# Early fixed- and register-addressed loads of the dispatch buffer on the sync queue at the end of the attention pipeline, with the matching semaphore counts

A Trainium2 kernel in raw Bass, reviewed for correctness before it was run.

## The reference

~~~python
import numpy as np
import jax
import jax.numpy as jnp
def _softmax(x, axis=-1):
    return jax.nn.softmax(x, axis=axis)
def _gelu(x):
    return jax.nn.gelu(x, approximate=True)
def _silu(x):
    return jax.nn.silu(x)
def _sigmoid(x):
    return jax.nn.sigmoid(x)
def _layernorm(x, axis=-1, eps=1e-05):
    m = jnp.mean(x, axis=axis, keepdims=True)
    v = jnp.var(x, axis=axis, keepdims=True)
    return (x - m) / jnp.sqrt(v + eps)
def _scatter_add(tgt, idx, src, axis=0):
    return tgt.at[idx].add(src)
def _segment_sum(src, seg, n):
    return jax.ops.segment_sum(src, seg, n)
kernel_name = 'mk_seq_preln_d1_jaxref_r8_f6f91c'
def setup_inputs(seed: int=0):
    np.random.seed(seed)
    _w = jnp.asarray
    def _L0_attn_setup():
        import jax, jax.numpy as jnp
        import numpy as np
        NUM_HEAD = 16
        D_Q = 64
        D_KV = 64
        ROPE_BASE = 10000.0
        def _cos_sin(seq_len, dim):
            pos = jnp.arange(seq_len, dtype=jnp.float32)[:, None]
            ids = jnp.arange(dim // 2, dtype=jnp.float32)
            theta = ROPE_BASE ** (-2.0 * ids) / (dim // 2)
            r = pos * theta[None, :]
            return (jnp.cos(r), jnp.sin(r))
        def _rope(x, cos, sin):
            b, s, d = x.shape
            xv = x.reshape(b, s, d // 2, 2)
            x0, x1 = (xv[..., 0], xv[..., 1])
            out = jnp.stack([x0 * cos - x1 * sin, x1 * cos + x0 * sin], axis=-1)
            return out.reshape(b, s, d)
        key = jax.random.key(seed)
        ks = jax.random.split(key, 10)
        d_model, d_q, d_kv = (128, D_Q, D_KV)
        b, s = (2, 256)
        w = lambda k, i, o: jax.random.normal(k, (i, o), dtype=jnp.float32) * 0.02
        return {'x': jax.random.normal(ks[0], (b, s, d_model), dtype=jnp.float32), 'Wd_q_w': w(ks[1], d_model, d_q), 'Wd_q_b': jnp.zeros((d_q,), jnp.float32), 'Wu_q_w': w(ks[2], d_q, d_model), 'Wu_q_b': jnp.zeros((d_model,), jnp.float32), 'Wq_r_w': w(ks[3], d_q, d_model), 'Wq_r_b': jnp.zeros((d_model,), jnp.float32), 'Wk_r_w': w(ks[4], d_model, d_model), 'Wk_r_b': jnp.zeros((d_model,), jnp.float32), 'Wd_kv_w': w(ks[5], d_model, d_kv), 'Wd_kv_b': jnp.zeros((d_kv,), jnp.float32), 'Wu_k_w': w(ks[6], d_kv, d_model), 'Wu_k_b': jnp.zeros((d_model,), jnp.float32), 'Wu_v_w': w(ks[7], d_kv, d_model), 'Wu_v_b': jnp.zeros((d_model,), jnp.float32), 'Wo_w': w(ks[8], d_model, d_model), 'Wo_b': jnp.zeros((d_model,), jnp.float32)}
    _L0_attn_in = _L0_attn_setup()
    def _L0_ffn_setup():
        import jax, jax.numpy as jnp
        import numpy as np
        B, S, D_MODEL, D_FF, N_EXPERTS, TOP_K = (4, 128, 128, 512, 24, 2)
        key = jax.random.key(seed)
        ks = jax.random.split(key, 7)
        sd = 1.0 / np.sqrt(D_MODEL)
        sf = 1.0 / np.sqrt(D_FF)
        return {'x': jax.random.normal(ks[0], (B, S, D_MODEL), jnp.float32), 'gate_w': jax.random.uniform(ks[1], (D_MODEL, N_EXPERTS), jnp.float32, -sd, sd), 'gate_b': jax.random.uniform(ks[2], (N_EXPERTS,), jnp.float32, -sd, sd), 'w1': jax.random.uniform(ks[3], (N_EXPERTS, D_MODEL, D_FF), jnp.float32, -sd, sd), 'b1': jax.random.uniform(ks[4], (N_EXPERTS, D_FF), jnp.float32, -sd, sd), 'w2': jax.random.uniform(ks[5], (N_EXPERTS, D_FF, D_MODEL), jnp.float32, -sf, sf), 'b2': jax.random.uniform(ks[6], (N_EXPERTS, D_MODEL), jnp.float32, -sf, sf)}
    _L0_ffn_in = _L0_ffn_setup()
    _d = {'L0_attn_x': _L0_attn_in['x'], 'L0_attn_Wd_q_w': _L0_attn_in['Wd_q_w'], 'L0_attn_Wd_q_b': _L0_attn_in['Wd_q_b'], 'L0_attn_Wu_q_w': _L0_attn_in['Wu_q_w'], 'L0_attn_Wu_q_b': _L0_attn_in['Wu_q_b'], 'L0_attn_Wq_r_w': _L0_attn_in['Wq_r_w'], 'L0_attn_Wq_r_b': _L0_attn_in['Wq_r_b'], 'L0_attn_Wk_r_w': _L0_attn_in['Wk_r_w'], 'L0_attn_Wk_r_b': _L0_attn_in['Wk_r_b'], 'L0_attn_Wd_kv_w': _L0_attn_in['Wd_kv_w'], 'L0_attn_Wd_kv_b': _L0_attn_in['Wd_kv_b'], 'L0_attn_Wu_k_w': _L0_attn_in['Wu_k_w'], 'L0_attn_Wu_k_b': _L0_attn_in['Wu_k_b'], 'L0_attn_Wu_v_w': _L0_attn_in['Wu_v_w'], 'L0_attn_Wu_v_b': _L0_attn_in['Wu_v_b'], 'L0_attn_Wo_w': _L0_attn_in['Wo_w'], 'L0_attn_Wo_b': _L0_attn_in['Wo_b'], 'L0_ffn_gate_w': _L0_ffn_in['gate_w'], 'L0_ffn_gate_b': _L0_ffn_in['gate_b'], 'L0_ffn_w1': _L0_ffn_in['w1'], 'L0_ffn_b1': _L0_ffn_in['b1'], 'L0_ffn_w2': _L0_ffn_in['w2'], 'L0_ffn_b2': _L0_ffn_in['b2']}
    _x0 = _d['L0_attn_x']
    _d['L0_attn_x'] = jax.random.normal(jax.random.fold_in(jax.random.key(seed), 1), (16, 256, 128), dtype=_x0.dtype)
    del _x0
    return _d
def reference(L0_attn_x, L0_attn_Wd_q_w, L0_attn_Wd_q_b, L0_attn_Wu_q_w, L0_attn_Wu_q_b, L0_attn_Wq_r_w, L0_attn_Wq_r_b, L0_attn_Wk_r_w, L0_attn_Wk_r_b, L0_attn_Wd_kv_w, L0_attn_Wd_kv_b, L0_attn_Wu_k_w, L0_attn_Wu_k_b, L0_attn_Wu_v_w, L0_attn_Wu_v_b, L0_attn_Wo_w, L0_attn_Wo_b, L0_ffn_gate_w, L0_ffn_gate_b, L0_ffn_w1, L0_ffn_b1, L0_ffn_w2, L0_ffn_b2):
    def _L0_attn_ref(x, Wd_q_w, Wd_q_b, Wu_q_w, Wu_q_b, Wq_r_w, Wq_r_b, Wk_r_w, Wk_r_b, Wd_kv_w, Wd_kv_b, Wu_k_w, Wu_k_b, Wu_v_w, Wu_v_b, Wo_w, Wo_b):
        import jax, jax.numpy as jnp
        import numpy as np
        NUM_HEAD = 16
        D_Q = 64
        D_KV = 64
        ROPE_BASE = 10000.0
        def _cos_sin(seq_len, dim):
            pos = jnp.arange(seq_len, dtype=jnp.float32)[:, None]
            ids = jnp.arange(dim // 2, dtype=jnp.float32)
            theta = ROPE_BASE ** (-2.0 * ids) / (dim // 2)
            r = pos * theta[None, :]
            return (jnp.cos(r), jnp.sin(r))
        def _rope(x, cos, sin):
            b, s, d = x.shape
            xv = x.reshape(b, s, d // 2, 2)
            x0, x1 = (xv[..., 0], xv[..., 1])
            out = jnp.stack([x0 * cos - x1 * sin, x1 * cos + x0 * sin], axis=-1)
            return out.reshape(b, s, d)
        b, s, d_model = x.shape
        h = NUM_HEAD
        hd = d_model // h
        scale = jnp.sqrt(jnp.float32(h + D_KV + D_Q))
        def heads(t):
            return t.reshape(b, s, h, hd).transpose(0, 2, 1, 3)
        cos, sin = _cos_sin(s, d_model)
        ct_q = x @ Wd_q_w + Wd_q_b
        qt_c = heads(ct_q @ Wu_q_w + Wu_q_b)
        qt_r = heads(_rope(ct_q @ Wq_r_w + Wq_r_b, cos, sin))
        query = qt_c + qt_r
        ct_kv = x @ Wd_kv_w + Wd_kv_b
        kt_c = heads(ct_kv @ Wu_k_w + Wu_k_b)
        kt_r = heads(_rope(x @ Wk_r_w + Wk_r_b, cos, sin))
        key = kt_c + kt_r
        value = heads(ct_kv @ Wu_v_w + Wu_v_b)
        attn = jnp.einsum('bhqd,bhkd->bhqk', query, key) / scale
        attn = jax.nn.softmax(attn, axis=-1)
        out = jnp.einsum('bhqk,bhkd->bhqd', attn, value)
        out = out.transpose(0, 2, 1, 3).reshape(b, s, d_model)
        return out @ Wo_w + Wo_b
    def _L0_ffn_ref(x, gate_w, gate_b, w1, b1, w2, b2):
        import jax, jax.numpy as jnp
        import numpy as np
        B, S, D_MODEL, D_FF, N_EXPERTS, TOP_K = (4, 128, 128, 512, 24, 2)
        b, s, d = x.shape
        xt = x.reshape(-1, d)
        t = xt.shape[0]
        scores = xt @ gate_w + gate_b
        topv, topi = jax.lax.top_k(scores, TOP_K)
        gates = jax.nn.softmax(topv, axis=-1)
        cw = jnp.zeros((t, N_EXPERTS), x.dtype).at[jnp.arange(t)[:, None], topi].add(gates)
        out = jnp.zeros_like(xt)
        for e in range(N_EXPERTS):
            h = jax.nn.gelu(xt @ w1[e] + b1[e], approximate=False)
            y = h @ w2[e] + b2[e]
            out = out + cw[:, e:e + 1] * y
        return out.reshape(b, s, d)
    x = L0_attn_x
    x = x + _L0_attn_ref(_layernorm(x, axis=-1), L0_attn_Wd_q_w, L0_attn_Wd_q_b, L0_attn_Wu_q_w, L0_attn_Wu_q_b, L0_attn_Wq_r_w, L0_attn_Wq_r_b, L0_attn_Wk_r_w, L0_attn_Wk_r_b, L0_attn_Wd_kv_w, L0_attn_Wd_kv_b, L0_attn_Wu_k_w, L0_attn_Wu_k_b, L0_attn_Wu_v_w, L0_attn_Wu_v_b, L0_attn_Wo_w, L0_attn_Wo_b)
    x = x + _L0_ffn_ref(_layernorm(x, axis=-1), L0_ffn_gate_w, L0_ffn_gate_b, L0_ffn_w1, L0_ffn_b1, L0_ffn_w2, L0_ffn_b2)
    return x
_drawn_inputs = setup_inputs
def setup_inputs(seed=0):
    import zlib
    import numpy as np
    out = dict(_drawn_inputs(seed))
    spreads = {'L0_attn_Wd_q_b': (0.0, 0.8),
     'L0_attn_Wu_q_b': (0.0, 0.8),
     'L0_attn_Wq_r_b': (0.0, 0.8),
     'L0_attn_Wk_r_b': (0.0, 0.8),
     'L0_attn_Wd_kv_b': (0.0, 0.768),
     'L0_attn_Wu_k_b': (0.0, 0.8),
     'L0_attn_Wu_v_b': (0.0, 0.1),
     'L0_attn_Wo_b': (0.0, 0.1)}
    factors = {'L0_attn_Wd_q_w': 8.0,
     'L0_attn_Wu_q_w': 8.0,
     'L0_attn_Wq_r_w': 8.0,
     'L0_attn_Wk_r_w': 8.0,
     'L0_attn_Wd_kv_w': 8.0,
     'L0_attn_Wu_k_w': 8.0,
     'L0_attn_Wu_v_w': 6.039,
     'L0_ffn_b1': 4.377,
     'L0_ffn_b2': 3.14}
    for name, (base, spread) in spreads.items():
        noise = np.random.default_rng([zlib.crc32(name.encode()), seed]).standard_normal(out[name].shape)
        drawn = base * np.exp(spread * noise) if base else spread * noise
        out[name] = jnp.asarray(drawn.astype(out[name].dtype))
    for name, factor in factors.items():
        out[name] = (out[name] * factor).astype(out[name].dtype)
    return out
~~~

## The kernel before

This version passed the check below.

Parts that the change does not touch are left out, as marked.

~~~python
from contextlib import ExitStack
import numpy as np
import concourse.bass as bass
from concourse import mybir
F32 = mybir.dt.float32
BF16 = mybir.dt.bfloat16
U32 = mybir.dt.uint32
I32 = mybir.dt.int32
ALU = mybir.AluOpType
ACT = mybir.ActivationFunctionType
AX = mybir.AxisListType
P = 128
NB, S, D = 16, 256, 128
H, HD = 16, 8
DQ = 64
NE, DF, TOPK = 24, 512, 2
FC = DF // P
QT = S // P
T = NB * S
NT = T // P
NG = 4
NQ = H // NG
NP = 3
VW = 32
KR = NP * NP * HD
SCALE = float(H + 2 * DQ) ** -0.5
EPS = 1e-5
REG = T + P
ROWW = D + 4
TILES = (TOPK * T + NE * (P - 1)) // P
UNROLL, SLOTS = 8, 8
TILES = -(-TILES // UNROLL) * UNROLL
CHUNK = 4
PADR = 16
PADDED, PLAN = 4, 17
C_ID, C_TRI, C_ONE = 0, P, 2 * P
C_COS = 3 * P
C_SIN = C_COS + 2 * S
C_EXP = C_SIN + 2 * S
C_BASE = C_EXP + NE
C_PART = C_BASE + NE
C_PAD = C_PART + 1
C_OWN = C_PAD + 1
C_STEP = C_OWN + 2 * NE
NCONST = C_STEP + 2
W_D = 0
W_U = W_D + P
W_KR = W_U + 5 * P
W_O = W_KR + 2 * P
W_G = W_O + P
W_B1 = W_G + NE
W_B = W_B1 + NE * FC
NW = W_B + 8
R_O, R_G = 0, P
NR = R_G + NE
# ... lines 56 to 59 left out
def shape_constants():
# ... lines 61 to 75 left out
    c[:, C_EXP:C_EXP + NE] = np.arange(NE)
    c[:, C_BASE:C_BASE + NE] = np.arange(NE) * REG
    c[:, C_PART] = p
    c[:, C_PAD] = TOPK * T
    for i in range(2):
        n = i * P + p
        own, left = n * PADR // P, n - NE * P // PADR
        c[:, C_OWN + i * NE:C_OWN + (i + 1) * NE] = ROWW * (own[:, None] == np.arange(NE))
        c[:, C_STEP + i] = ROWW * np.where(left < 0, n * PADR % P, NE * REG + PADR * left)
    return c
def result_rows():
    p, t, k = np.ogrid[0:P, 0:NT, 0:TOPK]
    return (TOPK * (P * t + p) + k).astype(np.uint32).reshape(P, NT * TOPK)
def build(nc, x_in, w_in, r_in, b2_in, w1_in, w2_in, c_in, rows_in, out):
    with ExitStack() as ctx:
        def sb(name, shape, dt=F32):
            return ctx.enter_context(nc.sbuf_tensor(name, shape, dt))
        def ps(name, shape):
            return ctx.enter_context(nc.psum_tensor(name, shape, F32))
        def sem(name):
            return ctx.enter_context(nc.semaphore(name))
        dispatched = nc.dram_tensor("dispatched", ((NE + 1) * REG, ROWW), F32, kind="Internal").ap()
        weighed_out = nc.dram_tensor("weighed_out", (2, P, S), F32, kind="Internal").ap()
        inverse_out = nc.dram_tensor("inverse_out", (H, S), F32, kind="Internal").ap()
        parts_out = nc.dram_tensor("parts_out", (2, NP, D * S), BF16, kind="Internal").ap()
        results = nc.dram_tensor("results", (TOPK * T, D), F32, kind="Internal").ap()
# ... lines 102 to 157 left out
        count = sb("count", [P, 3, NE])
        counti = sb("counti", [P, NE], I32)
        past = sb("past", [P, 2, NE])
        place_ = sb("place_", [P, 4])
# ... lines 162 to 168 left out
        gtmp = sb("gtmp", [P, 2, NT])
        tin = [sb(f"tin{i}", [P, ROWW]) for i in range(SLOTS)]
        ridx = [sb(f"ridx{i}", [P, 1], U32) for i in range(SLOTS)]
        tT = [turn1[:, 0:P], turn2[:, 0:P]]
# ... lines 173 to 186 left out
        def own_columns(i, first, n):
            v = vm[i][:, :, :, :]
            return bass.AP(tensor=v.tensor, offset=v.offset + first,
                           ap=[v.ap[0], [2 * VW, QT * H // 2], [VW + VW // 2, 2], [1, n]])
        ident = consts[:, C_ID:C_ID + P]
        mturn = pm[0:NP * NG, 0:S]
        IN_USE = 2 * H * S // DF
        SPREAD = 16 * (NP + 1)
        HALF = H // 2
        ld_x0, ld_id, ld_c, ld_w, ld_x, ld_r, ld_w1, ld_b2, ld_w2 = (sem(n) for n in (
            "ld_x0", "ld_id", "ld_c", "ld_w", "ld_x", "ld_r", "ld_w1", "ld_b2", "ld_w2"))
        set_v, set_p, bias_st = sem("set_v"), sem("set_p"), sem("bias_st")
        id_done = sem("id_done")
        pad_st = sem("pad_st")
# ... lines 201 to 222 left out
        gate_st, gexp_done = sem("gate_st"), sem("gexp_done")
        tile_in = [sem(f"tile_in{i}") for i in range(SLOTS)]
        tile_out = [sem(f"tile_out{i}") for i in range(SLOTS)]
        tT_full, tT_done, ridx_done, w1_done = sem("tT_full"), sem("tT_done"), sem("ridx_done"), sem("w1_done")
# ... lines 227 to 234 left out
        def known_count(eng, value):
            return value if isinstance(value, int) else eng.compute_val(value)
        def wait_apart(eng, s, value):
            if isinstance(value, int):
# ... lines 239 to 263 left out
        class Tile:
            def __init__(self, turn, k, ahead):
                self.n = turn * UNROLL + (k + ahead)
                self.round, self.slot = turn * (UNROLL // SLOTS) + (k + ahead) // SLOTS, (k + ahead) % SLOTS
                self.pair = self.slot % 2
                self.real = not isinstance(self.n, int) or 0 <= self.n < TILES
        def expert_of(eng, tile):
            return eng.value_load(table[0:1, 0, bass.ds(tile.n, 1)], min_val=0, max_val=NE - 1)
        class Held:
            def __init__(self, b):
# ... lines 274 to 276 left out
        def leading(b, s, q):
            return (b, s, q + 3) if q < 1 else (b + 1, 1 - s, q - 1)
        def turning(b, s, q):
            return (b, s, q + 2) if q < 2 else (b + 1, 1 - s, q - 2)
        def leads(held, q):
            return held.attend if q < 1 else held.lead
        def turns(held, q):
            return held.attend if q < 2 else held.lead
        block = ctx.enter_context(nc.Block())
        @block.sync
        def _(sp):
# ... lines 288 to 340 left out
                sp.dma_start(inverse_out.rearrange("n (k w) -> n k w", k=HD), few[:, :]).then_inc(inv_out, 16)
            def load_weighed(b):
                stores, used = known_count(sp, (b + 1) * 16), known_count(sp, b)
                wait(sp, weighed_st, stores)
                wait(sp, wo_full, used)
                sp.dma_start(outT[:, :], weighed_rows()[:, S:(HD + 1) * S]).then_inc(nums_in, 16)
                wait(sp, inv_out, stores)
                wait(sp, norm_st, used)
                sp.dma_start(sums[:, :], inverse_out[:, None, :].broadcast_to([H, HD, S])).then_inc(sums_in, 16)
            def step(b, s):
                held = Held(b)
                known = isinstance(b, int)
                if held.lead and not (known and b == 0):
                    spread_rows(b + 1, 1 - s, 1)
                if held.weigh:
                    store_weighed(b - 1)
                if held.attend:
                    add_maxima(*turning(b, s, 0))
                if held.weigh:
                    load_few(b - 1)
                if held.project and not (known and b < 2):
                    e = (b - 2) * (NE // (NB - 4))
                    sp.dma_start(w1[:, bass.ds(e, NE // (NB - 4)), 0:DF], w1v[:, bass.ds(e, NE // (NB - 4)), :]).then_inc(ld_w1, 16)
                if known and b < 2:
                    e = slice(b * NE // 2, (b + 1) * NE // 2)
                    sp.dma_start(w1[:, e, DF:DF + D], b2_in.partition_broadcast(P).rearrange("p (e d) -> p e d", e=NE)[:, e, :]
                                 ).then_inc(ld_b2, 16)
                if known and NB - 4 <= b < NB:
                    n = (NE - IN_USE) // 4
                    e = IN_USE + n * (b - (NB - 4))
                    sp.dma_start(w2[:, e:e + n, :, :], w2v[:, e:e + n, :, :]).then_inc(ld_w2, 16)
                if held.attend:
                    add_maxima(*turning(b, s, 1))
                if held.weigh:
                    store_inverse(b - 1)
                if held.project:
                    store_parts(b + 2)
                if held.lead:
                    add_maxima(*turning(b, s, 2))
                if held.weigh:
                    load_weighed(b - 1)
                if known and b == NB:
                    second_weights(0, IN_USE)
                if held.project:
                    spread_rows(b + 2, s, 0)
                if held.lead:
                    add_maxima(*turning(b, s, 3))
            def second_weights(first, last):
                sp.wait_ge(s2_full, NB * H)
                for e in range(first, last, 4):
                    sp.dma_start(w2[:, e:e + 4, :, :], w2v[:, e:e + 4, :, :]).then_inc(ld_w2, 16)
            sp.wait_ge(neg_st, 2)
            store_parts(0)
            for half in range(2):
                spread_rows(0, 0, half)
            store_parts(1)
            add_maxima(0, 0, 0)
            spread_rows(1, 1, 0)
            add_maxima(0, 0, 1)
            spread_rows(1, 1, 1)
            pipeline(sp, step)
            sp.wait_ge(table_done, 1)
            sp.wait_ge(sent, QT * TOPK * 16 * NB)
            sp.wait_ge(pads_out, 32)
            def step(turn, k):
                t = Tile(turn, k, 0)
                if not t.real:
                    return
                first = sp.value_load(table[0:1, 1, bass.ds(t.n, 1)], min_val=0, max_val=NE * REG)
                wait(sp, ridx_done, t.n - (SLOTS - 1))
                sp.dma_start(tin[t.slot][:, :], dispatched[bass.ds(first, P), :]).then_inc(tile_in[t.slot], 16)
            tile_pipeline(sp, step)
            for u in range(SLOTS):
                sp.wait_ge(tile_out[u], 16 * (TILES // SLOTS))
            sp.wait_ge(w1_done, TILES)
            rv = results.rearrange("(t p k) d -> p t (k d)", p=P, k=TOPK)
            for c in range(NT // CHUNK):
                sp.dma_start(chunk(c).rearrange("p t k d -> p t (k d)"), rv[:, c * CHUNK:(c + 1) * CHUNK, :]).then_inc(back[c], 16)
            ov = out.rearrange("p (t d) -> p t d", t=NT)
            for c in range(NT // CHUNK):
                sp.wait_ge(final[c % 2], c // 2 + 1)
                sp.dma_start(ov[:, c * CHUNK:(c + 1) * CHUNK, :], x_all[:, c * CHUNK:(c + 1) * CHUNK, :]).then_inc(stored, 16)
            sp.wait_ge(stored, 16 * (NT // CHUNK))
        @block.tensor
        def _(pe):
            def pass1(m, s, h):
                if h % HALF == 0:
# ... lines 428 to 503 left out
            def rank(b):
                wait(pe, chosen_done, b + 1)
                wait(pe, x2_done, min(b + 2, NB) if isinstance(b, int) else b + 2)
                w = QT * NE
                nc.tensor.matmul(pa[:, 0:w], tri16[:, :], chosen[:, :, :].rearrange("p t e -> p (t e)"),
# ... lines 509 to 534 left out
                            wait(pe, r2_done, b + 3)
                            plain(b + 2, pb)
                        elif h == 6:
                            wait(pe, qk_done, b + 3)
                            values(b + 2)
                    if held.prepare:
                        if h == 8:
                            x_turned(b + 3)
                        elif h == 10:
                            compress(b + 3)
                        elif h == 13:
                            wait(pe, ct_done, b + 4)
                            rotary(b + 3, 0, r1_full, pb)
                    if held.mix:
                        if h == 4:
                            project_out(b - 2)
                        elif h == 12:
                            x2_turned(b - 2, s)
                        elif h == 14:
                            gate(b - 2)
                    if held.route and h == 8:
                        rank(b - 3)
            pe.wait_ge(ld_id, 16)
            pe.wait_ge(ld_w, 32)
            for m in range(2):
                x_turned(m)
                compress(m)
                pe.wait_ge(ct_done, m + 1)
                wait(pe, r1_done, m)
                rotary(m, 0, r1_full, lead_banks[0])
                wait(pe, r2_done, m)
                rotary(m, 1, r2_full, lead_banks[1])
                wait(pe, qk_done, m)
                plain(m, lead_banks[2])
                values(m)
            pe.wait_ge(bias_st, 5)
            out_bias()
            pe.wait_ge(obias_st, 1)
            x_turned(2)
            compress(2)
            pe.wait_ge(ct_done, 3)
            pe.wait_ge(r1_done, 2)
            rotary(2, 0, r1_full, pb)
            pe.wait_ge(set_v, 8)
            pe.wait_ge(id_done, 1)
            for h in range(NG):
                pass1(0, 0, h)
            for j in range(2):
                for g in range(NG):
                    pass1(0, 0, NG * (j + 1) + g)
                turn_max(0, 0, j)
            pe.wait_ge(qk_done, 2)
            pipeline(pe, step)
            pe.wait_ge(plan_st, PLAN)
            pe.wait_ge(rank_done, NB + 1)
            for i in range(2):
                mm = nc.tensor.transpose(pa[0:1, i * P:(i + 1) * P], place_[:, i:i + 1], ident)
            mm.then_inc(table_full, 1)
            pe.wait_ge(table_done, 1)
            pe.wait_ge(ld_w2, 16 * (4 + IN_USE // 4))
            def turn_tile(t):
                wait(pe, tile_in[t.slot], (t.round + 1) * 16)
                nc.tensor.transpose(tps[t.pair][:, 0:P], tin[t.slot][:, 0:D], ident).then_inc(tT_full, 1)
            def hidden(t):
                wait(pe, tT_done, t.n + 1)
                for c in range(FC):
                    mm = nc.tensor.matmul(hps[t.pair][:, :, :].rearrange("p a s -> p (a s)")[:, c * P:(c + 1) * P],
                                          w1s[t.slot % 4][:, c * P:(c + 1) * P], tT[t.pair], start=True, stop=True)
                mm.then_inc(h_full, 1)
            def result(t, e):
                wait(pe, gelu_done, t.n + 1)
                wait(pe, y_done, t.n - 1)
                for c in range(FC):
                    mm = nc.tensor.matmul(yps[t.pair][:, 0, 0:D], hT[t.pair][:, c, :],
                                          w2[:, bass.ds(e, 1), c, :].rearrange("p o d -> p (o d)"), start=(c == 0), stop=(c == FC - 1))
                mm.then_inc(y_full, 1)
            def tile_step(turn, k):
                after, now, before = Tile(turn, k, 1), Tile(turn, k, 0), Tile(turn, k, -1)
                if before.real:
                    e = expert_of(pe, before)
                if after.real:
                    turn_tile(after)
                if now.real:
                    hidden(now)
                if before.real:
                    result(before, e)
            turn_tile(Tile(0, 0, 0))
            tile_pipeline(pe, tile_step)
        @block.scalar
        def _(act):
            def exponents(b, h):
                if h % NG == 0:
                    wait(act, pv_full, b * H + (h - NG))
                wait(act, s2_full, b * H + (h + 1))
                nc.scalar.activation(pr[h // NG % 2][:, h % NG, :, :], s2[h % 2][:, :, :], ACT.Exp,
                                     scale=SCALE).then_inc(exp_done, 1)
            def take_maxima(m, j):
                wait(act, mt_full, m * NQ + (j + 1))
                if j < 2:
                    wait(act, max_in[j + 2], m * 16)
                else:
                    wait(act, max_in[j - 2], (m + 1) * 16)
                nc.scalar.copy(mrow[j % 2][:, :], mturn).then_inc(mt_done, 1)
            def first_part(b):
                wait(act, qk_done, b + 1)
# ... lines 640 to 658 left out
            def normalise_x(b, t):
                if isinstance(b, int) and b < 5:
                    act.wait_ge(shift1_st, 6)
                wait_apart(act, xT_full, b)
                last = nc.scalar.activation(xn[:, t, :], x_all[:, bass.ds(b * QT + t, 1), :].rearrange("p o d -> p (o d)"),
                                            ACT.Identity, bias=shift1[:, bass.ds(b * QT + t, 1)],
                                            scale=rstd1[:, bass.ds(b * QT + t, 1)])
                if t == QT - 1:
                    last.then_inc(xn_done, 1)
            def normalise_rows(b, s, t):
                if t == 0:
                    wait_apart(act, sent, (b - 1) * (QT * TOPK * 16))
                wait_apart(act, shift_st, (b + 1) * 2)
                last = nc.scalar.activation(pay[s][:, t, :, 0:D], x_all[:, bass.ds(b * QT + t, 1), :].broadcast_to([P, TOPK, D]),
                                            ACT.Identity, bias=shift2[:, t:t + 1], scale=rstd2[:, t:t + 1])
                if t == QT - 1:
# ... lines 675 to 727 left out
            def tile_step(turn, k):
# ... lines 729 to 733 left out
                for c in range(FC):
                    last = nc.scalar.activation(hT[t.pair][:, c, :], hps[t.pair][:, :, :].rearrange("p a s -> p (a s)")[:, c * P:(c + 1) * P],
                                                ACT.Gelu, bias=wts[:, bass.ds(e * FC + (W_B1 + c), 1)])
                last.then_inc(gelu_done, 1)
            tile_pipeline(act, tile_step)
# ... lines 739 to 747 left out
        def _(dve):
# ... lines 749 to 760 left out
            def normalise_x(b):
                dve.wait_ge(rstd1_st, 2 if b < 2 else 4)
                wait(dve, xT_full, b)
                for t in range(QT):
                    last = nc.vector.tensor_scalar(xn[:, t, :], x_all[:, bass.ds(b * QT + t, 1), :].rearrange("p o d -> p (o d)"),
                                                   mv1[:, bass.ds(b * QT + t, 1), 0:1].rearrange("p o d -> p (o d)"),
                                                   rstd1[:, bass.ds(b * QT + t, 1)], ALU.subtract, ALU.mult)
                last.then_inc(xn_done, 1)
            def take_rotary(b, full, turn, col, done, free, bank):
# ... lines 770 to 786 left out
            def take_out(b):
                wait(dve, wo_full, b + 1)
                wait(dve, xb_done, b + 1)
                xs = x_all[:, bass.ds(b * QT, QT), :]
                nc.vector.tensor_tensor(xs, pa[:, 0:S].rearrange("p (t d) -> p t d", t=QT), xs, ALU.add).then_inc(x2_done, 1)
            def row_stats(b):
                wait_apart(dve, x2_done, b + 1)
                for t in range(QT):
                    nc.vector.bn_stats(st2[:, t, :], x_all[:, bass.ds(b * QT + t, 1), :].rearrange("p o d -> p (o d)")).then_inc(ln2_st, 1)
            def row_means(b):
                wait_apart(dve, ln2_st, b * 2 * QT + QT)
                for t in range(QT):
                    nc.vector.bn_aggr(mv2[:, t, :], st2[:, t, :]).then_inc(ln2_st, 1)
            TOP = 7
# ... lines 801 to 808 left out
            def best_experts(b):
                wait_apart(dve, top_st, b * TOP + 2)
                for t in range(QT):
                    nc.vector.max_index(arg8[:, t, :], top8[:, t, :], sc[:, t, :]).then_inc(top_st, 1)
                nc.vector.tensor_copy(top_all[:, bass.ds(b * QT, QT), :], top8[:, :, 0:TOPK]).then_inc(top_st, 1)
            def expert_numbers(b):
                wait(dve, top_st, b * TOP + 5)
# ... lines 816 to 825 left out
            POS = 3
# ... lines 827 to 853 left out
                        if h == 1:
                            take_rotary(b + 2, r2_full, turn2, C_SIN, r2_done, False, pb)
                        elif h == 4:
                            take_qk(b + 2, pb)
                    if held.prepare and h == 14:
                        take_rotary(b + 3, r1_full, turn1, C_COS, r1_done, True, pb)
                    if held.weigh and h == 10:
                        invert_sums(b - 1)
                    if held.mix:
                        if h == 3:
                            normalise_out(b - 2)
                        elif h == 5:
                            take_out(b - 2)
                        elif h == 6:
                            row_stats(b - 2)
                        elif h == 7:
                            row_means(b - 2)
                        elif h == 15:
                            gate_scores(b - 2)
                    if held.route:
                        if h == 0:
                            best_scores(b - 3)
                        elif h == 2:
                            best_experts(b - 3)
                        elif h == 3:
                            expert_numbers(b - 3)
                        elif h == 5:
                            mark(b - 3)
                        elif h == 6:
                            mark_tokens(b - 3)
                        elif h == 9:
                            next_rows(b - 3, 1 - s)
                        elif h == 10:
                            choose_rows(b - 3, 1 - s)
                        elif h == 11:
                            sum_rows(b - 3)
                        elif h == 12:
                            place(b - 3)
            links = [0]
            def link(ins):
                links[0] += 1
                ins.then_inc(plan_st, 1)
                dve.wait_ge(plan_st, links[0])
            nc.vector.memset(vm[0][:, :, :, :], 0.0).then_inc(set_v, 1)
            nc.vector.memset(pay[0][:, :, :, D:ROWW], 0.0).then_inc(set_v, 1)
            nc.vector.memset(pay[1][:, :, :, D:ROWW], 0.0).then_inc(set_v, 1)
            dve.wait_ge(ld_x0, 16)
            stats_x(0, 2 * QT)
            dve.wait_ge(set_v, 1)
            nc.vector.memset(own_columns(0, 0, 1), 1.0).then_inc(set_v, 1)
            normalise_x(0)
            nc.vector.memset(vm[1][:, :, :, :], 0.0).then_inc(set_v, 1)
            dve.wait_ge(ld_c, 16)
            nc.vector.tensor_copy(tri16[:, :], consts[:, C_TRI:C_TRI + P]).then_inc(set_v, 1)
            nc.vector.tensor_copy(one16[:, :], consts[:, C_ONE:C_ONE + P]).then_inc(set_v, 1)
            nc.vector.tensor_copy(rk[1][:, QT, :], consts[:, C_BASE:C_BASE + NE]).then_inc(rank_done, 1)
            dve.wait_ge(set_v, 5)
            nc.vector.memset(own_columns(1, 0, 1), 1.0).then_inc(set_v, 1)
            dve.wait_ge(ld_w, 32)
            for i in range(2):
                c = W_B + 1 + 3 * i
                nc.vector.tensor_scalar(biasqk[:, i, :], consts[:, C_COS:C_COS + S], wts[:, c + 1:c + 2], wts[:, c:c + 1],
                                        ALU.mult, ALU.add).then_inc(bias_st, 1)
            dve.wait_ge(bias_st, 2)
            for i in range(2):
                c = W_B + 1 + 3 * i
                nc.vector.scalar_tensor_tensor(biasqk[:, i, :], consts[:, C_SIN:C_SIN + S], wts[:, c + 2:c + 3],
                                               biasqk[:, i, :], ALU.mult, ALU.add).then_inc(bias_st, 1)
            nc.vector.tensor_copy(sums[:, 0:D], wts[:, W_B + 7:W_B + 8].broadcast_to([P, D])).then_inc(bias_st, 1)
            take_rotary(0, r1_full, turn1, C_COS, r1_done, True, lead_banks[0])
            normalise_x(1)
            take_rotary(0, r2_full, turn2, C_SIN, r2_done, False, lead_banks[1])
            dve.wait_ge(ld_x, 32)
            stats_x(2 * QT, 4 * QT)
            take_qk(0, lead_banks[2])
            stats_x(4 * QT, 10 * QT)
            take_rotary(1, r1_full, turn1, C_COS, r1_done, True, lead_banks[0])
            take_rotary(1, r2_full, turn2, C_SIN, r2_done, False, lead_banks[1])
            take_qk(1, lead_banks[2])
            normalise_x(2)
            dve.wait_ge(ld_r, 16)
            dve.wait_ge(obias_full, 1)
            nc.vector.tensor_tensor(brow[:, R_O:R_O + D], pb[:, 0:D], brow[:, R_O:R_O + D], ALU.add).then_inc(obias_st, 1)
            take_rotary(2, r1_full, turn1, C_COS, r1_done, True, pb)
            for j in range(NQ - 1):
                for g in range(NG):
                    maximum(0, 0, j, g)
            pipeline(dve, step)
            after = rk[(NB - 1) % 2][:, QT, :]
            dve.wait_ge(rank_done, NB + 1)
            link(nc.vector.tensor_tensor(own_ends[:, :, :], after[:, None, :].broadcast_to([P, 2, NE]),
                                         consts[:, C_OWN:C_OWN + 2 * NE].rearrange("p (i e) -> p i e", i=2), ALU.mult))
            link(nc.vector.tensor_reduce(firsts[:, 0, :], own_ends[:, :, :], AX.X, ALU.add))
            link(nc.vector.tensor_tensor(firsts[:, 1, :], firsts[:, 0, :], consts[:, C_STEP:C_STEP + 2], ALU.add))
            link(nc.vector.tensor_copy(pad_rows[:, :], firsts[:, 1, :]))
            link(nc.vector.tensor_tensor(count[:, 0, :], after, consts[:, C_BASE:C_BASE + NE], ALU.subtract))
            link(nc.vector.tensor_scalar(counti[:, :], count[:, 0, :], float(P - 1), None, ALU.add))
            link(nc.vector.tensor_scalar(counti[:, :], counti[:, :], 7, None, ALU.arith_shift_right))
            link(nc.vector.tensor_copy(count[:, 1, :], counti[:, :]))
            link(nc.vector.tensor_tensor_scan(count[:, 2, :], consts[:, C_ONE:C_ONE + NE], count[:, 1, :], 0.0, ALU.mult, ALU.add))
            part = consts[:, C_PART:C_PART + 1]
# ... lines 955 to 958 left out
            link(nc.vector.tensor_tensor(place_[:, 3:4], part, place_[:, 3:4], ALU.subtract))
            link(nc.vector.tensor_scalar(place_[:, 2:3], place_[:, 2:3], float(REG), None, ALU.mult))
            link(nc.vector.scalar_tensor_tensor(place_[:, 1:2], place_[:, 3:4], float(P), place_[:, 2:3], ALU.mult, ALU.add))
            link(nc.vector.tensor_scalar(place_[:, 1:2], place_[:, 1:2], float(NE * REG), None, ALU.min))
            assert links[0] == PLAN
            dve.wait_ge(table_full, 1)
# ... lines 965 to 967 left out
            def take_tile(t):
                wait(dve, tT_full, t.n + 1)
                nc.vector.tensor_copy(tT[t.pair], tps[t.pair][:, 0:P]).then_inc(tT_done, 1)
                wait(dve, tile_out[t.slot], t.round * 16)
                nc.vector.tensor_copy(ridx[t.slot][:, :], tin[t.slot][:, D:D + 1].bitcast(U32)).then_inc(ridx_done, 1)
            def take_weights(t, e):
                wait(dve, y_done, t.n - 3)
                nc.vector.tensor_copy(w1s[t.slot % 4], w1[:, bass.ds(e, 1), :].rearrange("p o f -> p (o f)")).then_inc(w1_done, 1)
            def take_result(t):
                wait(dve, y_full, t.n + 1)
                nc.vector.tensor_tensor(yo[t.slot], yps[t.pair][:, 0, 0:D], w1s[t.slot % 4][:, DF:DF + D], ALU.add).then_inc(y_done, 1)
            def tile_step(turn, k):
                later, after, before = Tile(turn, k, 2), Tile(turn, k, 1), Tile(turn, k, -1)
# ... lines 981 to 1013 left out
        def _(pool):
# ... lines 1015 to 1049 left out
            def add_out_bias(b):
                wait_apart(pool, xn_done, b + 1)
                xs = x_all[:, bass.ds(b * QT, QT), :]
                nc.gpsimd.tensor_tensor(xs, xs, brow[:, None, R_O:R_O + D].broadcast_to([P, QT, D]), ALU.add).then_inc(xb_done, 1)
            def add_biases(b):
# ... lines 1055 to 1070 left out
            def send(b, s, t):
                if t == 0:
                    wait_apart(pool, sent, (b - 1) * (QT * TOPK * 16))
                    nc.gpsimd.tensor_copy(pay[s][:, :, :, D].bitcast(U32),
                                          rows[:, bass.ds(b * QT, QT), :]).then_inc(idx_done, 1)
                    wait(pool, idx_done, b + 1)
                    wait_apart(pool, pos_st, (b + 1) * 3)
                    wait_apart(pool, xn2_done, b + 1)
                for k in range(TOPK):
                    n = t * TOPK + k
                    nc.gpsimd.indirect_dma_start(
                        dispatched, bass.IndirectOffsetOnAxis(ap=pos[:, n:n + 1], axis=0),
                        pay[s][:, t, k, :], None).then_inc(sent, 16)
            def send_padding():
                pool.wait_ge(plan_st, PADDED)
                pool.wait_ge(pad_st, 2)
                windows = dispatched.rearrange("r (w o) -> (r w) o", o=1)
                for i in range(2):
                    nc.gpsimd.indirect_dma_start(
                        windows, bass.IndirectOffsetOnAxis(ap=pad_rows[:, i:i + 1], axis=0),
                        padt.rearrange("p k w -> p (k w)"), None).then_inc(pads_out, 16)
            def make_padding():
# ... lines 1093 to 1098 left out
            def step(b, s):
                held = Held(b)
                if isinstance(b, int) and b == 1:
                    deviation_x(10 * QT, NT, 6)
                if held.attend:
                    split_maxima(*turning(b, s, 0)[::2])
                if held.project:
                    sum_turns(b + 2)
                if held.lead:
                    give_values(b + 1, 1 - s)
                if held.send:
                    send(b - 4, s, 1)
                if held.attend:
                    split_maxima(*turning(b, s, 1)[::2])
                if held.project:
                    leave(b + 2)
                    add_out_bias(b + 2)
                if held.lead:
                    split_maxima(*turning(b, s, 2)[::2])
                if held.mix:
                    deviation_rows(b - 2)
                if held.project:
                    third_part(b + 2)
                if held.lead:
                    split_maxima(*turning(b, s, 3)[::2])
                if held.route:
                    send(b - 3, 1 - s, 0)
                if held.prepare:
                    add_biases(b + 3)
                if isinstance(b, int) and b == NB - 1:
                    make_padding()
            def minus_one(i):
                nc.gpsimd.memset(spread[64:96, i, 1, :, :].rearrange("p h s -> p (h s)"), -1.0).then_inc(neg_st, 1)
            nc.gpsimd.memset(powers[:, 0, :], -0.5).then_inc(set_p, 1)
            nc.gpsimd.memset(powers[:, 1, :], EPS).then_inc(set_p, 1)
            nc.gpsimd.memset(powers[:, 2, :], -1.0).then_inc(set_p, 1)
            pool.wait_ge(set_p, 3)
            minus_one(0)
            pool.wait_ge(neg_st, 1)
            deviation_x(0, 2 * QT, 0)
            pool.wait_ge(shift1_st, 2)
            minus_one(1)
            pool.wait_ge(neg_st, 2)
            pool.wait_ge(set_v, 8)
            pool.wait_ge(ld_r, 16)
            pool.wait_ge(bias_st, 4)
            for m in range(2):
                add_biases(m)
                sum_turns(m)
                if m == 0:
                    deviation_x(2 * QT, 4 * QT, 2)
                leave(m)
                third_part(m)
                if m == 0:
                    give_values(0, 0)
            deviation_x(4 * QT, 10 * QT, 4)
            add_biases(2)
            pool.wait_ge(obias_st, 1)
            for m in range(2):
                add_out_bias(m)
            for j in range(2):
                split_maxima(0, j)
            pool.wait_ge(ld_x, 32)
            pipeline(pool, step)
            send_padding()
            def tile_step(turn, k):
                t = Tile(turn, k, -1)
                if not t.real:
                    return
                wait_apart(pool, y_done, t.n + 1)
                nc.gpsimd.indirect_dma_start(results, bass.IndirectOffsetOnAxis(ap=ridx[t.slot][:, 0:1], axis=0),
                                             yo[t.slot], None, bounds_check=TOPK * T - 1,
                                             oob_is_err=False).then_inc(tile_out[t.slot], 16)
            tile_pipeline(pool, tile_step)
            for c in range(0, NT // CHUNK, 2):
                pool.wait_ge(summed, c + 1)
                xs = x_all[:, c * CHUNK:(c + 1) * CHUNK, :]
                nc.gpsimd.tensor_tensor(xs, xs, chunk(c)[:, :, 0, :], ALU.add).then_inc(final[0], 1)
def kernel(**inputs):
    import concourse.bacc as bacc
    from concourse.bass_utils import run_bass_kernel_spmd
    a = {k.split("_", 1)[1]: np.ascontiguousarray(v) for k, v in inputs.items()}
    x = a["attn_x"].reshape(NT, P, D).transpose(1, 0, 2).reshape(P, NT * D)
    def turned(w):
        return w.reshape(*w.shape[:-1], D // 2, 2)[..., ::-1].reshape(w.shape)
    def col(v):
        return v.reshape(-1, 1)
# ... lines 1186 to 1203 left out
    aps = [nc.dram_tensor("in_" + k, v.shape, mybir.dt.from_np(v.dtype), kind="ExternalInput").ap() for k, v in arrays.items()]
    out = nc.dram_tensor("out", (P, NT * D), F32, kind="ExternalOutput").ap()
# ... lines 1206 to 1210 left out
~~~

## The change

The change exercises the path that the expert phase uses before that phase starts: one plain load and one load with a register-held row, both from `dispatched` into `tin[0]`. They are issued by the sync engine at step `b == NB`, while the other engines finish mixing and routing. The row register comes from `counti`, which is zeroed at the start so that its value is known. The two loads add 32 to `tile_in[0]` and the memset adds 1 to `set_v`, and the waits on both semaphores are moved to match.

~~~diff
--- before.py
+++ after.py
@@ -380,8 +380,14 @@
                 if held.weigh:
                     load_weighed(b - 1)
                 if known and b == NB:
                     second_weights(0, IN_USE)
+                    sp.dma_start(tin[0][:, :], dispatched[bass.ds(0, P), :]).then_inc(tile_in[0], 16)
+                    sp.wait_ge(tile_in[0], 16)
+                    sp.wait_ge(set_v, 9)
+                    e0 = sp.value_load(counti[0:1, bass.ds(0, 1)], min_val=0, max_val=NE * REG)
+                    sp.dma_start(tin[0][:, :], dispatched[bass.ds(e0, P), :]).then_inc(tile_in[0], 16)
+                    sp.wait_ge(tile_in[0], 32)
                 if held.project:
                     spread_rows(b + 2, s, 0)
                 if held.lead:
                     add_maxima(*turning(b, s, 3))
@@ -574,9 +580,9 @@
             compress(2)
             pe.wait_ge(ct_done, 3)
             pe.wait_ge(r1_done, 2)
             rotary(2, 0, r1_full, pb)
-            pe.wait_ge(set_v, 8)
+            pe.wait_ge(set_v, 9)
             pe.wait_ge(id_done, 1)
             for h in range(NG):
                 pass1(0, 0, h)
             for j in range(2):
@@ -592,9 +598,9 @@
             mm.then_inc(table_full, 1)
             pe.wait_ge(table_done, 1)
             pe.wait_ge(ld_w2, 16 * (4 + IN_USE // 4))
             def turn_tile(t):
-                wait(pe, tile_in[t.slot], (t.round + 1) * 16)
+                wait(pe, tile_in[t.slot], (t.round + 1) * 16 + (32 if t.slot == 0 else 0))
                 nc.tensor.transpose(tps[t.pair][:, 0:P], tin[t.slot][:, 0:D], ident).then_inc(tT_full, 1)
             def hidden(t):
                 wait(pe, tT_done, t.n + 1)
                 for c in range(FC):
@@ -893,22 +899,23 @@
             def link(ins):
                 links[0] += 1
                 ins.then_inc(plan_st, 1)
                 dve.wait_ge(plan_st, links[0])
+            nc.vector.memset(counti[:, :], 0).then_inc(set_v, 1)
             nc.vector.memset(vm[0][:, :, :, :], 0.0).then_inc(set_v, 1)
             nc.vector.memset(pay[0][:, :, :, D:ROWW], 0.0).then_inc(set_v, 1)
             nc.vector.memset(pay[1][:, :, :, D:ROWW], 0.0).then_inc(set_v, 1)
             dve.wait_ge(ld_x0, 16)
             stats_x(0, 2 * QT)
-            dve.wait_ge(set_v, 1)
+            dve.wait_ge(set_v, 2)
             nc.vector.memset(own_columns(0, 0, 1), 1.0).then_inc(set_v, 1)
             normalise_x(0)
             nc.vector.memset(vm[1][:, :, :, :], 0.0).then_inc(set_v, 1)
             dve.wait_ge(ld_c, 16)
             nc.vector.tensor_copy(tri16[:, :], consts[:, C_TRI:C_TRI + P]).then_inc(set_v, 1)
             nc.vector.tensor_copy(one16[:, :], consts[:, C_ONE:C_ONE + P]).then_inc(set_v, 1)
             nc.vector.tensor_copy(rk[1][:, QT, :], consts[:, C_BASE:C_BASE + NE]).then_inc(rank_done, 1)
-            dve.wait_ge(set_v, 5)
+            dve.wait_ge(set_v, 6)
             nc.vector.memset(own_columns(1, 0, 1), 1.0).then_inc(set_v, 1)
             dve.wait_ge(ld_w, 32)
             for i in range(2):
                 c = W_B + 1 + 3 * i
@@ -1138,9 +1145,9 @@
             deviation_x(0, 2 * QT, 0)
             pool.wait_ge(shift1_st, 2)
             minus_one(1)
             pool.wait_ge(neg_st, 2)
-            pool.wait_ge(set_v, 8)
+            pool.wait_ge(set_v, 9)
             pool.wait_ge(ld_r, 16)
             pool.wait_ge(bias_st, 4)
             for m in range(2):
                 add_biases(m)
~~~

## The check

The check is the build for the chip, then a run in the instruction-level simulator with its race detector on. The run must end, and the outputs must be finite and agree with the reference within bounds. The ways it can end:

A. it passes
B. a data race: two accesses to the same memory (SBUF, PSUM or DRAM) that nothing orders, a PSUM bank conflict among them
C. a semaphore race: a wait that different increments can meet, or an increment or clear that is not ordered with a wait and can change what the wait sees
D. deadlock or hang: instructions wait on each other for ever, whether the build finds the cycle, the simulator stops, or the run times out
E. NaN or inf turns up in an output or on the way
F. wrong values: finite, but they differ from the reference by more than the check allows
G. a read of memory that was never written or still holds another tile's data, or an access out of bounds
H. the build refuses the kernel: no space, an operand or instruction that the hardware rules do not allow, or a check of the builder such as low-precision accumulation
I. the chip stops the program with an error

## The review, before the run

**`set_v`.** The DVE now makes nine increments: `counti`, `vm[0]`, `pay[0]`, `pay[1]`, `own_columns(0)`, `vm[1]`, `tri16`, `one16`, `own_columns(1)`. `vm[0]` is second, so `wait_ge(set_v, 2)` is right. `vm[1]` is sixth, so 6 is right. PE and Pool wait for 9. All increments come from one in-order engine, so no foreign increment can meet a wait. A `set_v` wait in a part not shown would be off by one, but none is visible.

**`tile_in[0]`.** SP waits for 16 after the first extra load and for 32 after the second, so only one load is in flight at a time. The first real tile brings the count to 48, and PE waits for `(0 + 1) * 16 + 32 = 48`. `TILES` is 87 rounded up to 88, which is 11 rounds per slot, so the last count is 208. The other slots keep their old values.

**`tin[0]`.** There are three successive DMA writes, and SP waits between them. PE and DVE read only after count 48. Nothing stale is consumed.

**Deadlock.** SP blocks only on its own DMAs and on `set_v`, which was complete long before. At `b == NB`, `load_weighed(b - 1)` has already been issued and no later step needs SP. This is safe.

**Bounds and dtypes.** `counti` is I32 and the memset writes 0. If `e0` reached its maximum NE*REG, the load would take P rows inside the (NE+1)*REG allocated. This is safe. The values moved are overwritten by the real tile 0, so the output should not change.

**`counti`, write after read.** SP reads it with `sp.value_load(counti[0:1, bass.ds(0, 1)], ...)`. The DVE writes it again in the plan, with `tensor_scalar(counti[:, :], count[:, 0, :], float(P - 1), ...)` and then with the shift.

`set_v >= 9` orders the memset before the load. Nothing orders the load before the plan's writes. The plan starts on `dve.wait_ge(rank_done, NB + 1)`, which depends on the DVE, PE, ACT and Pool finishing the last batches.

At `b == NB` the new code is SP's last work in the pipeline, because `attend`, `lead` and `project` no longer hold and the weigh work has been issued. After the load SP increments only `tile_in[0]`, through the DMA. Besides SP, only PE waits on that, after `table_done`, which comes after the plan. In time the load probably comes first, but no semaphore says so.

**`dispatched` in DRAM.** Before the change SP touched it only after `sp.wait_ge(sent, QT * TOPK * 16 * NB)` and `sp.wait_ge(pads_out, 32)`. Both new loads come before those waits. At that point Pool still issues `indirect_dma_start(dispatched, ...)` for about batches 12 to 15, and then `send_padding`.

By actual rows, expert 0 gets about 8192/24 = 341 rows, or 21 per batch. Rows 0..127 therefore fill around batch 6, and later scatters should land at row 128 and beyond. Those early writes probably reach SP through Pool's own waits on `sent`. This separation rests on the routing data. If the detector takes a scatter's destination as the whole tensor, the loads race with scatters in flight on another queue. The Trainium skill's page on DMA says that only a completion semaphore orders one DMA after another, and SP has not waited on `sent` here.

**Unwritten rows.** If expert 0 were unusually rare, some of rows 0..127 could still be NaN when loaded. This is a low risk.

**Least trusted place.** It is the block after `second_weights(0, IN_USE)`. It has one definite unordered pair on `counti` and a second likely pair on `dispatched`. It passes only if the detector ignores register loads and also resolves scatters by row.

Chances: A 0.24, B 0.68, C 0.02, D 0.01, E 0.01, F 0.01, G 0.02, H 0.01, I 0.00.

Forecast: B

## The result

The version failed with a data race.

~~~text
RaceCondition: Single-core race (core 0)
WRITE(counti) without proper synchronization with prior op READ(counti) which is SP_sequencer instruction #540, but this WRITE is only synchronized with SP_sequencer instructions through #533.
Prior Instruction I-563 :  SP TensorLoad wait:S[set_v]>=9 out=[R[SP_tmp_load_counti_562]] in=[dt.int32@counti_set:[[24, 1], [1, 1]]] 
Current Instruction I-7535 : DVE TensorScalarPtr wait:S[plan_st]>=5 out=[dt.int32@counti_set:[[24, 128], [1, 24]]] in=[dt.float32@count_set:[[72, 128], [1, 24]], 127] op0=AluOpType.add reverse0=False op1=AluOpType.bypass reverse1=False apply_transpose=False is_tensor_scalar_addr=False is_scalar_tensor_tensor=False is_tensor_tensor_scan=False negate_second_output=False  update:S[plan_st]++1
~~~

## Why

**The fault.** The new block makes SP a reader of `counti`: `e0 = sp.value_load(counti[0:1, bass.ds(0, 1)], min_val=0, max_val=NE * REG)`. The DVE later writes the same buffer in the plan: `link(nc.vector.tensor_scalar(counti[:, :], count[:, 0, :], float(P - 1), None, ALU.add))`. No semaphore leads from the SP read to the DVE write.

**The one order that exists runs the other way.** The added `nc.vector.memset(counti[:, :], 0).then_inc(set_v, 1)` and `sp.wait_ge(set_v, 9)` put the memset before the read. The message prints that wait on the SP load: `wait:S[set_v]>=9`. This covers read after write. It says nothing about the next write.

**How the message matches the code.** Counted in code order, the plan's links are `own_ends`, the reduce into `firsts[:, 0, :]`, the add into `firsts[:, 1, :]`, the copy to `pad_rows`, the subtraction into `count[:, 0, :]`, and sixth the first write of `counti`. Each link waits for the count so far, so the sixth carries `wait:S[plan_st]>=5`, adds 127 and increments `plan_st`. That is the printed instruction I-7535. `plan_st` is incremented only by the DVE's own links in the code above, so it brings no news of SP.

The plan's entry, `dve.wait_ge(rank_done, NB + 1)`, sits behind the last batches. Through them the DVE knows of SP's work only up to `SP_sequencer instructions through #533`, while the load is #540. `second_weights(0, IN_USE)` issues four copies (IN_USE is 16, in steps of 4), and a `tin[0]` copy and waits follow before the load. It is plausible that #533 is the last copy of `load_weighed`, whose `sums_in` the normalisation needs, but the numbering is not printed.

Between the load and its own wait on `table_done`, SP raises only `tile_in[0]` in the code shown, through the second copy. The one visible waiter besides SP is PE in `turn_tile`, which comes after `pe.wait_ge(table_done, 1)` and so after the plan.

**Repair.** None is shown. The smallest one keeps the block and places `dve.wait_ge(tile_in[0], 32)` before the sixth link (not run). The second copy is issued after the load and uses `e0`, so its completion follows the read. Until the plan ends, only the two extra copies can raise this semaphore, because SP's tile loads wait for `table_done`. SP's block needs nothing from the plan, so no cycle arises.

This orders the pair rather than hiding it. Taking out the whole change would also cure it: that is the version before, which passed, and tile 0 overwrites what the block loads anyway.

**What has nothing to do with the fault.** The `set_v` waits raised to 2, 6 and 9, and the extra 32 in `turn_tile`, match the increments. They neither cause nor prevent the race.

**Not settled.** Both new copies read `dispatched` before `sp.wait_ge(sent, QT * TOPK * 16 * NB)` and `sp.wait_ge(pads_out, 32)`. The message names only `counti`. Whether the checker would object to the `dispatched` reads against Pool's scatters once `counti` is ordered is not known.

## On a chip

The missing order is real, but wrong output from `counti` is unlikely: a late read would give at most 4096 + 127 or a tile count, within `NE * REG`, and the rows fetched into `tin[0]` are overwritten by the real tile 0 before PE uses them. This rests on the code; nothing shown ran on a chip, and the early reads of `dispatched` are not settled.

## The review in hindsight

The forecast was right, and the review put the pair that the tool reported first among its doubts. The deciding step was to ask for order in both directions: "`set_v >= 9` orders the memset before the load. Nothing orders the load before the plan's writes." It then followed what SP signals after the load, found only `tile_in[0]`, and saw that its waiter PE comes after the plan. It also did not let the likely timing stand in for a semaphore.

The second suspicion, `dispatched`, stays open. The message neither confirms nor refutes it. The semaphore counts that the review declared safe are not contradicted by the run.

## What to carry to other kernels

When a change adds a reader to a buffer that is rewritten later, check two orders: the last write before the read, and the read before the next write. A wait that proves the first says nothing of the second. A register load by a sequencer counts as a read of the buffer, and when the next writer is on another engine, something signalled after the read must reach that writer, directly or through a chain of waits. Being early in time, or loading data that is later overwritten, does not satisfy the race detector.
